# A change to a kernel

A Trainium2 kernel in raw Bass. Each change is traced through the code before it is run; then its result is given, and at the end why.

## The inputs

From the reference program:

~~~python
kernel_name = 'mk_flamingo_gated_d2_seqx_r8_37bc33'
~~~

The reference program's inputs, by name, type and shape:

~~~text
x: float32 [2, 512, 128]
ctx_768: float32 [2, 154, 96]
g_xattn: float32 [2]
g_ffn: float32 [2]
L0_xattn_Wq: float32 [128, 128]
L0_xattn_bq: float32 [128]
L0_xattn_Wk: float32 [96, 128]
L0_xattn_bk: float32 [128]
L0_xattn_Wv: float32 [96, 128]
L0_xattn_bv: float32 [128]
L0_xattn_W1: float32 [128, 256]
L0_xattn_b1: float32 [256]
L0_xattn_W2: float32 [256, 128]
L0_xattn_b2: float32 [128]
L0_ffn_w_gate: int32 [384, 128]
L0_ffn_w_up: int32 [384, 128]
L0_ffn_w_down: int32 [128, 384]
L1_xattn_Wq: float32 [128, 128]
L1_xattn_bq: float32 [128]
L1_xattn_Wk: float32 [96, 128]
L1_xattn_bk: float32 [128]
L1_xattn_Wv: float32 [96, 128]
L1_xattn_bv: float32 [128]
L1_xattn_Wo: float32 [128, 128]
L1_xattn_bo: float32 [128]
L1_ffn_Ws: float32 [128, 8]
L1_ffn_bs: float32 [8]
L1_ffn_Wg: float32 [8, 128, 344]
L1_ffn_Wu: float32 [8, 128, 344]
L1_ffn_Wd: float32 [8, 344, 128]
~~~

## The kernel

This version passes the check below. Parts that the changes do not touch are left out, as marked.

~~~python
import concourse.bass as bass
from concourse import mybir
from contextlib import ExitStack
import numpy as np
F32 = mybir.dt.float32
F32R = mybir.dt.float32r
I32 = mybir.dt.int32
U32 = mybir.dt.uint32
ALU = mybir.AluOpType
ACT = mybir.ActivationFunctionType
AX = mybir.AxisListType
B, T, D = 2, 512, 128
QT = T // 128
S, C = 154, 96
H, DH = 16, 8
G, J = 4, 4
SM = 128
SR = S - SM
KB = 160
HID = 2 * D
FH = 384
E, EF = 8, 344
FP = 352
ET = E * FP // 128
CHUNK = 384
CHUNKS = -(-ET * 128 // CHUNK)
RING = 4
SCALE = DH ** -0.5
CLAMP = 10000.0
FLOOR = 80.0
DEQ = 1.0 / 127.0
EPS = 1e-5
A_BANK, E_BANK, PV_BANK, TR_BANK, G_BANK = (0, 1), (2, 3), 4, 5, (6, 7)
def units():
    return [(l, b, j) for l in range(2) for b in range(B) for j in range(J)]
SKEW = {
    "tensor": {},
    "vector": {"shift": -1.6, "share": 1.0, "values": -3.0, "up": 0.5},
# ... lines 39 to 41 left out
EXPERTS = 21.8
SPLITS = 3.0
TILE = 3.0
CHAIN = 2.2
def schedule():
    first = {(0, 0): 0, (0, 1): 4, (1, 0): 12, (1, 1): 16}
    out = []
    def put(at, *steps, every=CHAIN):
        for n, step in enumerate(steps):
            out.append((at + n * every, step))
    put(-30, ("norm", 0, 0), ("normed", 0, 0), ("turn", 0, 0), ("query", 0, 0))
    put(2.5, ("norm", 0, 1), ("normed", 0, 1), ("turn", 0, 1), ("query", 0, 1))
    for u, (l, b, j) in enumerate(units()):
        slot = 8 * (first[l, b] + j)
        put(slot, *[("scan", u, k) for k in range(2 * QT)], every=1)
        put(slot + 8 + 1.5, ("shift", u))
        put(slot + 16 + 0.1, *[("exps", u, t) for t in range(5)], every=1)
        put(slot + 24 + 2.1, ("values", u))
        put(slot + 32 + 5.1, ("share", u))
    for b in range(B):
        put(8 * (first[0, b] + 8) - 1.7, ("join", 0, b), ("mlp_up", b, 0), ("mlp_up", b, 1), ("mlp_down", b),
            ("norm", 1, b), ("normed", 1, b), ("turn", 1, b), ("ffn_up", b, 0), ("ffn_up", b, 1),
            ("ffn_up", b, 2), ("ffn_down", b), ("norm", 2, b), ("normed", 2, b), ("turn", 2, b), ("query", 1, b))
        put(8 * (first[1, b] + 8) - 1.7, ("join", 1, b), ("out_proj", b), ("norm", 3, b), ("normed", 3, b),
            ("turn", 3, b), ("route", b))
    put(8 * 9.8, *[("split", n) for n in range(3 * CHUNKS)], every=SPLITS)
    for b in range(B):
        put(8 * (first[1, b] + 8) - 1.7 + 6.5 * CHAIN, ("comb", b))
    for n in range(B * ET):
        at = 8 * EXPERTS + n * TILE
        put(at, ("up", n))
        put(at + TILE * 1.5, ("weigh", n))
        put(at + TILE * 2.1, ("down", n))
    for b in range(B):
        put(8 * EXPERTS + ((b + 1) * ET + 3.2) * TILE, ("finish", b))
    return out
def experts_of(t):
    parts = []
    for row in range(4):
        e = hidden_block(t, row)[0]
        if parts and parts[-1][0] == e:
            parts[-1] = (e, parts[-1][1], 32 * row + 32)
        else:
            parts.append((e, 32 * row, 32 * row + 32))
    return parts
def hidden_block(t, row):
    turned = (row + 1) % 4 if t % 11 == 8 else row
    return divmod(4 * t + turned, FP // 32)
def ordered(timed, engine):
    skew = SKEW[engine]
    return [step for _, step in sorted(timed, key=lambda x: x[0] + skew.get(x[1][0], 0))]
def turns(steps, users):
    out, n = {}, 0
    for step in steps:
        if step[0] in users:
            out[step] = n
            n += users[step[0]]
    return out
def flamingo(nc, a, comb_rows, out):
    TIMED = schedule()
    STEPS = ordered(TIMED, "tensor")
    UNITS = units()
    SETUP = [("keys", 0), ("values_in", 0), ("values_in", 1), ("keys", 1)]
    g_turn = turns(SETUP + STEPS, {"keys": 1, "values_in": 1, "query": 1, "mlp_up": 1, "mlp_down": 1,
                                   "ffn_up": 2, "ffn_down": 1, "out_proj": 1, "route": 1})
    tr_turn = turns(STEPS, {"shift": 1, "share": 1, "join": 1, "turn": 1, "comb": 1, "finish": 1})
    norm_no = turns(STEPS, {"norm": 1})
    join_no = turns(STEPS, {"join": 1})
    ctx = ExitStack()
    with ctx:
        def sb(name, shape, dt=F32):
            return ctx.enter_context(nc.sbuf_tensor(name, shape, dt))
        def sem(name):
            return ctx.enter_context(nc.semaphore(name))
# ... lines 116 to 122 left out
        q_st = [sb("q_st0", [128, B, J, T], F32R), sb("q_st1", [128, B, J, T], F32R)]
        k_st = [sb("k_st0", [128, J, B, G * KB], F32R), sb("k_st1", [128, J, B, G * KB], F32R)]
        v_main = sb("v_main", [128, 2, B, H, DH + 1])
        is_rest = sb("is_rest", [128, 1])
        v_rest = sb("v_rest", [128, 2, B, J, 128])
        ex = sb("ex", [128, 2, 5, T])
# ... lines 129 to 133 left out
        ctx_t = sb("ctx_t", [C + 1, B, KB])
        head_mask = sb("head_mask", [128, G])
        ctx_r = sb("ctx_r", [C + 1, B, G, 32])
        wk = sb("wk", [C + 1, 2, D])
        wv = sb("wv", [C + 1, 2, D])
        wq = sb("wq", [128, 2, D])
        bq = sb("bq", [128, 2])
        w1 = sb("w1", [128, HID])
        b1 = sb("b1", [128, 2])
        w2 = sb("w2", [128, 2, D])
        wo = sb("wo", [128, D])
        bias_out = sb("bias_out", [128, 2, D])
        f_w = sb("f_w", [128, 3, FH])
        ident = sb("ident", [128, 128])
        iota = sb("iota", [128, E])
        bs = sb("bs", [128, E])
        ws = sb("ws", [128, E])
        raw = sb("raw", [128, 4, CHUNK])
        f_int = raw[:].rearrange("p n f -> p (n f)")[:, 0:3 * FH].bitcast(I32).rearrange("p (n f) -> p n f", n=3)
# ... lines 153 to 160 left out
        gate_in = sb("gate_in", [128, 4])
        gate = sb("gate", [128, 4])
# ... lines 163 to 165 left out
        mhalf = sb("mhalf", [128, QT])
# ... lines 167 to 173 left out
        dl = sb("dl", [128, 3, QT])
        tw = sb("tw", [128, 2, QT])
        pick = sb("pick", [128, 2, QT, E])
        comb = sb("comb", [128, B, QT, E])
        ps = ctx.enter_context(nc.psum_tensor("ps", [128, 8, 512], F32))
        KW = B * KB
        set_up = [ex[:, l, :, :].rearrange("p t c -> p (t c)") for l in range(2)]
        k_hi = [set_up[l][:, 0:KW] for l in range(2)]
        k_lo = [set_up[l][:, KW:2 * KW] for l in range(2)]
        k_rows = [set_up[l][:, 2 * KW:2 * KW + J * KW].rearrange("p (j c) -> p j c", j=J) for l in range(2)]
        ld_ctx, ld_q, ld_const = (sem(n) for n in ("ld_ctx", "ld_q", "ld_const"))
        ld_x = [sem(f"ld_x{b}") for b in range(B)]
        ld_mlp, ld_ffn, ld_moe, ld_gate = (sem(n) for n in ("ld_mlp", "ld_ffn", "ld_moe", "ld_gate"))
        ld_raw = [sem(f"ld_raw{n}") for n in range(4)]
        zeroed = sem("zeroed")
        zeroed_rest = sem("zeroed_rest")
        ctx_ready = sem("ctx_ready")
        rows_one = sem("rows_one")
        k_hi_done = sem("k_hi_done")
        k_in = [sem(f"k_in{l}") for l in range(2)]
        k_ready = [sem(f"k_ready{l}") for l in range(2)]
        w_ready = sem("w_ready")
        tanh_done = sem("tanh_done")
# ... lines 197 to 200 left out
        g_full = [sem("g_full0"), sem("g_full1")]
# ... lines 202 to 207 left out
        var_done, rstd_done, xn_done = sem("var_done"), sem("rstd_done"), sem("xn_done")
        halves_hi, halves_done = sem("halves_hi"), sem("halves_done")
        biased = sem("biased")
# ... lines 211 to 224 left out
        def g_bank(turn):
            return ps[:, G_BANK[turn % 2], :]
        def wait_g_free(eng, turn):
            if turn >= 2:
                eng.wait_ge(g_read[turn % 2], turn // 2)
        def wait_g_full(eng, turn):
            eng.wait_ge(g_full[turn % 2], turn // 2 + 1)
        def wait_g_read(eng, turn):
            eng.wait_ge(g_read[turn % 2], turn // 2 + 1)
        tr = ps[:, TR_BANK, :]
        def w_lo(w, first, last):
            base = (0, 0, ET * 128)[w]
            if w == 1 or w == 2 and first >= 6 * CHUNK:
                return room[1][:, base - 6 * CHUNK * (w == 2) + first:base - 6 * CHUNK * (w == 2) + last]
            return room[0][:, base + first:base + last]
        def halves(n):
            w, c = n // CHUNKS, n % CHUNKS
            first, last = c * CHUNK, min((c + 1) * CHUNK, ET * 128)
            return w_hi[w][:, first:last], w_lo(w, first, last)
        Y_BANK = (PV_BANK, G_BANK[0])
        G_TURNS = 1 + max(g_turn.values())
        def last_tile_of(e):
            return max(t for t in range(ET) if e in [part[0] for part in experts_of(t)])
        def stack_keys(engine, l, j):
            for first, to, width in ((0, 0, SM), (SM, G * SM, 32)):
                keys = k_rows[l][:, j, :].rearrange("p (b c) -> p b c", b=B)[:, :, first:first + width]
                last = engine.tensor_tensor(
                    k_st[l][:, j, :, to:to + G * width].rearrange("p b (g c) -> p b g c", g=G),
                    keys.unsqueeze(2).broadcast_to([128, B, G, width]),
                    head_mask[:].unsqueeze(1).unsqueeze(3).broadcast_to([128, B, G, width]), ALU.mult)
            return last
        LAST = len(UNITS)
        block = ctx.enter_context(nc.Block())
        @block.sync
        def _(sp):
            sp.dma_start(x[:, 0:QT, :], a["x"][0]).then_inc(ld_x[0], 16)
            sp.dma_start(ctx_t[0:C, :, 0:S], a["ctx_t"]).then_inc(ld_ctx, 16)
            sp.dma_start(wk[:, :, :], a["wk"]).then_inc(ld_ctx, 16)
            sp.dma_start(wv[:, :, :], a["wv"]).then_inc(ld_ctx, 16)
            sp.dma_start(x[:, QT:2 * QT, :], a["x"][1]).then_inc(ld_x[1], 16)
            def load_keys(l):
                wait_g_read(sp, g_turn[("keys", l)])
                for r, src in enumerate((k_hi[l], k_hi[l], k_lo[l])):
                    sp.dma_start(k_rows[l][32 * r:32 * r + 32, :, :], src).then_inc(k_in[l], 16)
            load_keys(0)
            def load_raw(n):
                w, c = n // CHUNKS, n % CHUNKS
                last = min((c + 1) * CHUNK, ET * 128)
                sp.dma_start(raw[:, n % 4, 0:last - c * CHUNK], a["experts"][:, w, c * CHUNK:last])\
                    .then_inc(ld_raw[n % 4], 16)
            for step in STEPS:
                if step[0] == "split":
                    n = step[1]
                    if n == 0:
                        sp.wait_ge(w_ready, 2)
                        for m in range(3):
                            load_raw(m)
                    if n + 3 < 3 * CHUNKS:
                        if n >= 1:
                            sp.wait_ge(split_lo, n)
                        load_raw(n + 3)
                if step[0] == "query":
                    _, l, b = step
                    wait_g_read(sp, g_turn[step])
                    for r, src in enumerate((qk_hi, qk_lo, qk_hi)):
                        sp.dma_start(q_st[l][32 * r:32 * r + 32, b, :, :].bitcast(F32), src[:, b, :])\
                            .then_inc(q_in[l * B + b], 16)
                    if (l, b) == (0, 0):
                        load_keys(1)
            sp.wait_ge(e_full, 5 * (LAST - J))
            for n in range(B * E):
                b, e = n // E, n % E
                if e == 0:
                    sp.wait_ge(tr_read, tr_turn[("comb", b)] + 1)
                    sp.dma_start(comb_rows[b], comb_t[:, b, :]).then_inc(comb_out, 16)
                    sp.wait_ge(comb_out, 16 * (b + 1))
                if n >= RING:
                    before = n - RING
                    sp.wait_ge(weighed, before // E * ET + last_tile_of(before % E) + 1)
                sp.dma_start(comb_row[:, n % RING, :], comb_rows[b, e:e + 1, :].broadcast_to([128, T]))\
                    .then_inc(comb_in[n % RING], 16)
            for b in range(B):
                sp.wait_ge(tr_read, tr_turn[("finish", b)] + 1)
                sp.dma_start(out[b], x[:, b * QT:(b + 1) * QT, :]).then_inc(stored, 16)
            sp.wait_ge(stored, 16 * B)
        @block.gpsimd
        def _(pool):
            nc.gpsimd.memset(v_rest[:].bitcast(U32), 0).then_inc(zeroed_rest, 1)
            pool.wait_ge(zeroed_rest, 1)
            nc.gpsimd.memset(q_st[0][96:128, 1, :, :].bitcast(U32), 0).then_inc(zeroed_rest, 1)
            pool.wait_ge(zeroed_rest, 2)
            nc.gpsimd.memset(q_st[1][96:128, :, :, :].bitcast(U32), 0).then_inc(zeroed_rest, 1)
            links = [0]
            def link(ins):
                links[0] += 1
                ins.then_inc(pool_chain, 1)
                pool.wait_ge(pool_chain, links[0])
            pool.wait_ge(ld_const, 48)
            pool.wait_ge(rows_one, 1)
            pool.wait_ge(zeroed_rest, 3)
            for step in ordered(TIMED, "gpsimd"):
                if step[0] == "norm":
                    _, i, b = step
                    pool.wait_ge(var_done, norm_no[step] + 1)
                    link(nc.gpsimd.tensor_scalar(rstd[:, b, :], mv[:, b, :, 1], EPS, None, ALU.add))
                    nc.gpsimd.tensor_tensor(rstd[:, b, :], rstd[:, b, :], mhalf[:], ALU.pow).then_inc(rstd_done, 1)
                if step[0] == "normed":
                    _, i, b = step
                    if i in (0, 2):
                        pool.wait_ge(xn_done, norm_no[("norm", i, b)] + 1)
                        pool.wait_ge(w_ready, 1)
                        xb = x[:, b * QT:(b + 1) * QT, :]
                        nc.gpsimd.tensor_tensor(xb, xb, bias_out[:, i // 2:i // 2 + 1, :].broadcast_to([128, QT, D]),
                                                ALU.add).then_inc(biased, 1)
                    if (i, b) == (0, 1):
                        pool.wait_ge(k_in[1], 16 * 3)
                        pool.wait_ge(rows_one, 1)
                        for j in range(J):
                            stack_keys(nc.gpsimd, 1, j).then_inc(k_ready[1], 1)
                if step[0] == "split":
                    n = step[1]
                    pool.wait_ge(split_hi, n + 1)
                    if n == 0:
                        pool.wait_ge(e_full, 5 * B * J)
                    hi, lo = halves(n)
                    nc.gpsimd.tensor_tensor(lo, raw[:, n % 4, 0:lo.shape[1]], hi.bitcast(F32), ALU.subtract)\
                        .then_inc(split_lo, 1)
                if step[0] == "weigh":
                    n = step[1]
                    b, t = n // ET, n % ET
                    pool.wait_ge(e_hid, n + 1)
                    if n:
                        pool.wait_ge(weighed, n)
                    for e, first, last in experts_of(t):
                        if first:
                            link(ins)
                        m = b * E + e
                        pool.wait_ge(comb_in[m % RING], 16 * (m // RING + 1))
                        h = h_all[n % RING][first:last, :]
                        ins = nc.gpsimd.tensor_tensor(h, h, comb_row[first:last, m % RING, :], ALU.mult)
                    ins.then_inc(weighed, 1)
        @block.scalar
        def _(act):
            act.dma_start(ident[:], a["ident"]).then_inc(ld_const, 16)
            act.dma_start(head_mask[:], a["head_mask"]).then_inc(ld_const, 16)
            act.dma_start(is_rest[:], a["is_rest"]).then_inc(ld_const, 16)
            act.dma_start(wq[:], a["wq"]).then_inc(ld_q, 16)
            act.dma_start(bq[:], a["bq"]).then_inc(ld_q, 16)
            act.dma_start(gate_in[:], a["gates"]).then_inc(ld_gate, 16)
            act.dma_start(bias_out[:], a["bias_out"]).then_inc(ld_gate, 16)
            act.dma_start(w1[:], a["w1"]).then_inc(ld_mlp, 16)
            act.dma_start(b1[:], a["b1"]).then_inc(ld_mlp, 16)
            act.dma_start(w2[:], a["w2"]).then_inc(ld_mlp, 16)
            act.dma_start(f_int, a["f_int"]).then_inc(ld_ffn, 16)
            act.dma_start(wo[:], a["wo"]).then_inc(ld_moe, 16)
            act.dma_start(iota[:], a["iota"]).then_inc(ld_moe, 16)
            act.dma_start(bs[:], a["bs"]).then_inc(ld_moe, 16)
            act.dma_start(ws[:], a["ws"]).then_inc(ld_moe, 16)
            act.wait_ge(ld_gate, 32)
            nc.scalar.activation(gate[:], gate_in[:], ACT.Tanh).then_inc(tanh_done, 1)
            for step in SETUP:
                if step[0] == "keys":
# ... lines 387 to 389 left out
                    nc.scalar.activation(k_hi[l].bitcast(F32R), g_bank(turn)[:, 0:KW], ACT.Copy)\
                        .then_inc(k_hi_done, 1)
            ups = 0
            for step in ordered(TIMED, "scalar"):
                kind = step[0]
                if kind == "query":
# ... lines 396 to 400 left out
                    act.wait_ge(w_ready, 1)
                    nc.scalar.activation(qk_hi[:, b, :].bitcast(F32R), g_bank(turn), ACT.Identity,
                                         bias=bq[:, l:l + 1]).then_inc(q_hi_done, 1)
                elif kind == "shift":
                    u = step[1]
# ... lines 406 to 408 left out
                elif kind == "exps":
                    _, u, t = step
                    n = 5 * u + t
                    if t == 0 and u < 2:
                        act.wait_ge(k_ready[u], J)
# ... lines 414 to 489 left out
        def _(dve):
            links = [0]
            def link(ins):
                links[0] += 1
                ins.then_inc(chain, 1)
                dve.wait_ge(chain, links[0])
            nc.vector.memset(mhalf[:], -0.5)
            link(nc.vector.memset(ctx_t[:, :, S:KB], 0.0))
            link(nc.vector.memset(ctx_t[C:C + 1, :, 0:S], 1.0))
            dve.wait_ge(ld_ctx, 48)
            for b in range(B):
                last = nc.vector.tensor_copy(ctx_r[:, b, :, :],
                                             ctx_t[:, b, SM:KB].unsqueeze(1).broadcast_to([C + 1, G, 32]))
            last.then_inc(ctx_ready, 1)
            for l in range(2):
                last = nc.vector.memset(k_rows[l][96:128, :, :], 1.0)
            last.then_inc(rows_one, 1)
            nc.vector.memset(q_st[0][96:128, 0, :, :].bitcast(U32), 0)
            nc.vector.memset(v_main[:], 1.0).then_inc(zeroed, 1)
            dve.wait_ge(ld_q, 32)
            nc.vector.tensor_scalar(wq[:], wq[:], SCALE, None, ALU.mult)
            nc.vector.tensor_scalar(bq[:], bq[:], SCALE, None, ALU.mult)
            dve.wait_ge(tanh_done, 1)
            for l in range(2):
                last = nc.vector.tensor_scalar(bias_out[:, l, :], bias_out[:, l, :], gate[:, l:l + 1], None, ALU.mult)
            last.then_inc(w_ready, 1)
            for step in SETUP:
                turn = g_turn[step]
                wait_g_full(dve, turn)
                if step[0] == "keys":
                    l = step[1]
                    dve.wait_ge(k_hi_done, l + 1)
                    nc.vector.tensor_tensor(k_lo[l].bitcast(F32R), g_bank(turn)[:, 0:KW], k_hi[l],
                                            ALU.subtract).then_inc(g_read[turn % 2], 1)
                else:
                    b = step[1]
                    if b == 0:
                        dve.wait_ge(zeroed, 1)
                        dve.wait_ge(zeroed_rest, 3)
                        dve.wait_ge(ld_const, 48)
# ... lines 530 to 534 left out
                    bank = g_bank(turn)
# ... lines 536 to 545 left out
            def stack_layer_0():
                dve.wait_ge(ld_const, 48)
                dve.wait_ge(k_in[0], 16 * 3)
                dve.wait_ge(rows_one, 1)
                for j in range(J):
                    stack_keys(nc.vector, 0, j).then_inc(k_ready[0], 1)
                dve.wait_ge(ld_ffn, 16)
                nc.vector.tensor_scalar(f_w[:], f_int, DEQ, None, ALU.mult).then_inc(w_ready, 1)
            for step in ordered(TIMED, "vector"):
                kind = step[0]
                if kind == "norm":
# ... lines 557 to 585 left out
                elif kind == "query":
# ... lines 587 to 592 left out
                    if (l, b) == (0, 0):
                        stack_layer_0()
# ... lines 595 to 631 left out
                elif kind in ("mlp_down", "out_proj", "ffn_down"):
# ... lines 633 to 636 left out
                    if kind != "ffn_down":
                        norm_before = [s for s in STEPS if s[0] == "norm" and s[1] in (0, 2)]
                        dve.wait_ge(biased, norm_before.index(("norm", 2 * col, b)) + 1)
# ... lines 640 to 701 left out
        def _(pe):
            def mm(o, lhsT, rhs, start=True, stop=True):
                return nc.tensor.matmul(o, lhsT, rhs, start=start, stop=stop, skip_group_check=True)
            pe.wait_ge(ctx_ready, 1)
            for step in SETUP:
                turn = g_turn[step]
                wait_g_free(pe, turn)
                bank = g_bank(turn)
                if step[0] == "keys":
                    last = mm(bank[:, 0:KW], wk[:, step[1], :], ctx_t[:].rearrange("c b s -> c (b s)"))
                else:
                    b = step[1]
                    mm(bank[:, 0:2 * D], ctx_t[:, b, 0:SM], wv[:].rearrange("c l d -> c (l d)"))
                    last = mm(bank[:, 2 * D:4 * D], ctx_r[:, b, :, :].rearrange("c g k -> c (g k)"),
                              wv[:].rearrange("c l d -> c (l d)"))
                last.then_inc(g_full[turn % 2], 1)
            pe.wait_ge(ld_const, 48)
            for step in ordered(TIMED, "tensor"):
                kind = step[0]
                if kind == "turn":
                    _, i, b = step
                    turn = tr_turn[step]
                    pe.wait_ge(xn_done, norm_no[("norm", i, b)] + 1)
# ... lines 725 to 729 left out
                elif kind == "query":
# ... lines 731 to 733 left out
                    pe.wait_ge(w_ready, 1)
                    pe.wait_ge(tr_read, tr_turn[("turn", 2 * l, b)] + 1)
                    mm(g_bank(turn), wq[:, l, :], xt[:, b, :]).then_inc(g_full[turn % 2], 1)
                elif kind == "scan":
                    _, u, k = step
                    l, b, j = UNITS[u]
                    n = 2 * QT * u + k
                    if k == 0 and j == 0:
                        pe.wait_ge(q_in[l * B + b], 16 * 3)
                        if (l, b) == (0, 0):
                            pe.wait_ge(zeroed, 1)
                        else:
                            pe.wait_ge(zeroed_rest, 2 + l)
                    if k == 0 and b == 0:
                        pe.wait_ge(k_ready[l], j + 1)
                    if n >= 2:
                        pe.wait_ge(a_read, n - 1)
# ... lines 751 to 778 left out
                elif kind == "values":
                    u = step[1]
                    l, b, j = UNITS[u]
                    if l:
# ... lines 783 to 836 left out
                elif kind == "ffn_up":
                    _, b, f = step
                    turn = g_turn[step]
                    if f == 0:
                        pe.wait_ge(w_ready, 2)
# ... lines 842 to 915 left out
def kernel(**inputs):
# ... lines 917 to 925 left out
    head_mask = _np.zeros((128, G), _np.float32)
# ... lines 927 to 930 left out
    is_rest = (_np.arange(128) % 32 < SR).astype(_np.float32).reshape(128, 1)
    order = [hidden_block(t, r) for t in range(ET) for r in range(4)]
    def tiles(w):
        blocks = _np.pad(w, ((0, 0), (0, 0), (0, FP - EF))).reshape(E, D, FP // 32, 32)
        return _np.stack([blocks[e, :, n, :] for e, n in order], 1).reshape(D, ET * 128)
# ... lines 936 to 960 left out
    aps = {k: nc.dram_tensor(f"in_{k}", v.shape, _mybir.dt.from_np(v.dtype), kind="ExternalInput").ap()
           for k, v in arrays.items()}
    out = nc.dram_tensor("out", (B, 128, QT, D), _mybir.dt.float32, kind="ExternalOutput").ap()
    comb_rows = nc.dram_tensor("comb_rows", (B, E, T), _mybir.dt.float32, kind="Internal").ap()
# ... lines 965 to 968 left out
~~~

## The check

Each version is built for the chip and then run in the instruction-level simulator with its race detector on. The run must end, and the outputs must be finite and agree with the reference within bounds. A version can fail by a data race, a semaphore race, a deadlock, NaN or inf, wrong values, a read of memory that it has not written, or a refusal by the build. The simulator fills memory that was never written with NaN and refuses most reads of bytes that still belong to an earlier tile.

## Change 1, to the kernel above

~~~diff
--- before.py
+++ after.py
@@ -35,43 +35,56 @@
     return [(l, b, j) for l in range(2) for b in range(B) for j in range(J)]
 SKEW = {
     "tensor": {},
-    "vector": {"shift": -1.6, "share": 1.0, "values": -3.0, "up": 0.5},
+    "vector": {"keys": 2.0, "shift": -1.6, "share": 1.0, "values": -3.0, "up": 0.5},
     "scalar": {"shift": 0.5, "values": 1.2},
     "gpsimd": {},
 }
+FIRST = {(0, 0): 0, (0, 1): 4, (1, 0): 12, (1, 1): 16}
+AFTER = {"shift": 9.5, "exps": 16.1, "values": 26.1, "share": 37.1, "join": -1.7}
 EXPERTS = 21.8
+SPLIT_SLOT = 9.8
+KEYS1, VALUES_IN, GATES, FFN_W, STACK, STACK1 = 9, 12, 10, 45, -4, 25
+WEIGH, DOWN = 1.5, 2.1
 SPLITS = 3.0
 TILE = 3.0
 CHAIN = 2.2
 def schedule():
-    first = {(0, 0): 0, (0, 1): 4, (1, 0): 12, (1, 1): 16}
+    first = FIRST
     out = []
     def put(at, *steps, every=CHAIN):
         for n, step in enumerate(steps):
             out.append((at + n * every, step))
-    put(-30, ("norm", 0, 0), ("normed", 0, 0), ("turn", 0, 0), ("query", 0, 0))
-    put(2.5, ("norm", 0, 1), ("normed", 0, 1), ("turn", 0, 1), ("query", 0, 1))
+    put(-50, ("norm", 0, 0), ("keys", 0), ("normed", 0, 0), ("turn", 0, 0), ("query", 0, 0))
+    put(-30, ("norm", 0, 1), ("normed", 0, 1), ("turn", 0, 1), ("query", 0, 1))
+    put(-5, ("stack", 0, 0))
+    put(KEYS1, ("keys", 1))
+    put(VALUES_IN, ("values_in", 0), ("values_in", 1))
+    put(GATES, ("gates",), ("bias", 0, 0), ("bias", 0, 1))
+    put(FFN_W, ("ffn_w",))
+    for j in range(1, J):
+        put(8 * j + STACK, ("stack", 0, j))
+    put(STACK1, *[("stack", 1, j) for j in range(J)], every=5)
     for u, (l, b, j) in enumerate(units()):
         slot = 8 * (first[l, b] + j)
         put(slot, *[("scan", u, k) for k in range(2 * QT)], every=1)
-        put(slot + 8 + 1.5, ("shift", u))
-        put(slot + 16 + 0.1, *[("exps", u, t) for t in range(5)], every=1)
-        put(slot + 24 + 2.1, ("values", u))
-        put(slot + 32 + 5.1, ("share", u))
+        put(slot + AFTER["shift"], ("shift", u))
+        put(slot + AFTER["exps"], *[("exps", u, t) for t in range(5)], every=1)
+        put(slot + AFTER["values"], ("values", u))
+        put(slot + AFTER["share"], ("share", u))
     for b in range(B):
-        put(8 * (first[0, b] + 8) - 1.7, ("join", 0, b), ("mlp_up", b, 0), ("mlp_up", b, 1), ("mlp_down", b),
+        put(8 * (first[0, b] + 8) + AFTER["join"], ("join", 0, b), ("mlp_up", b, 0), ("mlp_up", b, 1), ("mlp_down", b),
             ("norm", 1, b), ("normed", 1, b), ("turn", 1, b), ("ffn_up", b, 0), ("ffn_up", b, 1),
-            ("ffn_up", b, 2), ("ffn_down", b), ("norm", 2, b), ("normed", 2, b), ("turn", 2, b), ("query", 1, b))
-        put(8 * (first[1, b] + 8) - 1.7, ("join", 1, b), ("out_proj", b), ("norm", 3, b), ("normed", 3, b),
+            ("ffn_up", b, 2), ("ffn_down", b), ("norm", 2, b), ("normed", 2, b), ("turn", 2, b), ("query", 1, b), ("bias", 2, b))
+        put(8 * (first[1, b] + 8) + AFTER["join"], ("join", 1, b), ("out_proj", b), ("norm", 3, b), ("normed", 3, b),
             ("turn", 3, b), ("route", b))
-    put(8 * 9.8, *[("split", n) for n in range(3 * CHUNKS)], every=SPLITS)
+    put(8 * SPLIT_SLOT, *[("split", n) for n in range(3 * CHUNKS)], every=SPLITS)
     for b in range(B):
-        put(8 * (first[1, b] + 8) - 1.7 + 6.5 * CHAIN, ("comb", b))
+        put(8 * (first[1, b] + 8) + AFTER["join"] + 6.5 * CHAIN, ("comb", b))
     for n in range(B * ET):
         at = 8 * EXPERTS + n * TILE
         put(at, ("up", n))
-        put(at + TILE * 1.5, ("weigh", n))
-        put(at + TILE * 2.1, ("down", n))
+        put(at + TILE * WEIGH, ("weigh", n))
+        put(at + TILE * DOWN, ("down", n))
     for b in range(B):
         put(8 * EXPERTS + ((b + 1) * ET + 3.2) * TILE, ("finish", b))
     return out
@@ -101,11 +114,11 @@
     TIMED = schedule()
     STEPS = ordered(TIMED, "tensor")
     UNITS = units()
-    SETUP = [("keys", 0), ("values_in", 0), ("values_in", 1), ("keys", 1)]
-    g_turn = turns(SETUP + STEPS, {"keys": 1, "values_in": 1, "query": 1, "mlp_up": 1, "mlp_down": 1,
+    g_turn = turns(STEPS, {"keys": 1, "values_in": 1, "query": 1, "mlp_up": 1, "mlp_down": 1,
                                    "ffn_up": 2, "ffn_down": 1, "out_proj": 1, "route": 1})
     tr_turn = turns(STEPS, {"shift": 1, "share": 1, "join": 1, "turn": 1, "comb": 1, "finish": 1})
     norm_no = turns(STEPS, {"norm": 1})
+    bias_no = turns(STEPS, {"bias": 1})
     join_no = turns(STEPS, {"join": 1})
     ctx = ExitStack()
     with ctx:
@@ -177,22 +190,24 @@
         comb = sb("comb", [128, B, QT, E])
         ps = ctx.enter_context(nc.psum_tensor("ps", [128, 8, 512], F32))
         KW = B * KB
-        set_up = [ex[:, l, :, :].rearrange("p t c -> p (t c)") for l in range(2)]
+        set_up = [ex[:, 0, :, :].rearrange("p t c -> p (t c)"),
+                  q_st[1][:].rearrange("p b j t -> p (b j t)").bitcast(F32)]
         k_hi = [set_up[l][:, 0:KW] for l in range(2)]
         k_lo = [set_up[l][:, KW:2 * KW] for l in range(2)]
         k_rows = [set_up[l][:, 2 * KW:2 * KW + J * KW].rearrange("p (j c) -> p j c", j=J) for l in range(2)]
-        ld_ctx, ld_q, ld_const = (sem(n) for n in ("ld_ctx", "ld_q", "ld_const"))
+        ld_ctx, ld_v, ld_q, ld_ident, ld_mask = (sem(f"ld_{n}") for n in ("ctx", "v", "q", "ident", "mask"))
         ld_x = [sem(f"ld_x{b}") for b in range(B)]
         ld_mlp, ld_ffn, ld_moe, ld_gate = (sem(n) for n in ("ld_mlp", "ld_ffn", "ld_moe", "ld_gate"))
         ld_raw = [sem(f"ld_raw{n}") for n in range(4)]
+        half_there = sem("half_there")
+        ctx_padded = sem("ctx_padded")
+        ctx_ready = sem("ctx_ready")
         zeroed = sem("zeroed")
-        zeroed_rest = sem("zeroed_rest")
-        ctx_ready = sem("ctx_ready")
-        rows_one = sem("rows_one")
+        rows_one = [sem(f"rows_one{l}") for l in range(2)]
         k_hi_done = sem("k_hi_done")
         k_in = [sem(f"k_in{l}") for l in range(2)]
         k_ready = [sem(f"k_ready{l}") for l in range(2)]
-        w_ready = sem("w_ready")
+        q_scaled, bias_scaled, f_ready = sem("q_scaled"), sem("bias_scaled"), sem("f_ready")
         tanh_done = sem("tanh_done")
         a_full, a_read = sem("a_full"), sem("a_read")
         e_full, e_read = sem("e_full"), sem("e_read")
@@ -260,13 +275,7 @@
             sp.dma_start(x[:, 0:QT, :], a["x"][0]).then_inc(ld_x[0], 16)
             sp.dma_start(ctx_t[0:C, :, 0:S], a["ctx_t"]).then_inc(ld_ctx, 16)
             sp.dma_start(wk[:, :, :], a["wk"]).then_inc(ld_ctx, 16)
-            sp.dma_start(wv[:, :, :], a["wv"]).then_inc(ld_ctx, 16)
             sp.dma_start(x[:, QT:2 * QT, :], a["x"][1]).then_inc(ld_x[1], 16)
-            def load_keys(l):
-                wait_g_read(sp, g_turn[("keys", l)])
-                for r, src in enumerate((k_hi[l], k_hi[l], k_lo[l])):
-                    sp.dma_start(k_rows[l][32 * r:32 * r + 32, :, :], src).then_inc(k_in[l], 16)
-            load_keys(0)
             def load_raw(n):
                 w, c = n // CHUNKS, n % CHUNKS
                 last = min((c + 1) * CHUNK, ET * 128)
@@ -276,21 +285,37 @@
                 if step[0] == "split":
                     n = step[1]
                     if n == 0:
-                        sp.wait_ge(w_ready, 2)
+                        sp.wait_ge(f_ready, 1)
                         for m in range(3):
                             load_raw(m)
                     if n + 3 < 3 * CHUNKS:
                         if n >= 1:
                             sp.wait_ge(split_lo, n)
                         load_raw(n + 3)
+                if step[0] == "keys":
+                    l = step[1]
+                    wait_g_read(sp, g_turn[step])
+                    for r, src in enumerate((k_hi[l], k_hi[l], k_lo[l])):
+                        sp.dma_start(k_rows[l][32 * r:32 * r + 32, :, :], src).then_inc(k_in[l], 16)
                 if step[0] == "query":
                     _, l, b = step
                     wait_g_read(sp, g_turn[step])
                     for r, src in enumerate((qk_hi, qk_lo, qk_hi)):
                         sp.dma_start(q_st[l][32 * r:32 * r + 32, b, :, :].bitcast(F32), src[:, b, :])\
                             .then_inc(q_in[l * B + b], 16)
-                    if (l, b) == (0, 0):
-                        load_keys(1)
+                    if (l, b) == (0, 1):
+                        sp.dma_start(wv[:], a["wv"]).then_inc(ld_v, 16)
+                        sp.dma_start(is_rest[:], a["is_rest"]).then_inc(ld_v, 16)
+                        sp.dma_start(gate_in[:], a["gates"]).then_inc(ld_gate, 16)
+                        sp.dma_start(bias_out[:], a["bias_out"]).then_inc(ld_gate, 16)
+                        sp.dma_start(f_int, a["f_int"]).then_inc(ld_ffn, 16)
+                        sp.dma_start(w1[:], a["w1"]).then_inc(ld_mlp, 16)
+                        sp.dma_start(b1[:], a["b1"]).then_inc(ld_mlp, 16)
+                        sp.dma_start(w2[:], a["w2"]).then_inc(ld_mlp, 16)
+                        sp.dma_start(wo[:], a["wo"]).then_inc(ld_moe, 16)
+                        sp.dma_start(iota[:], a["iota"]).then_inc(ld_moe, 16)
+                        sp.dma_start(bs[:], a["bs"]).then_inc(ld_moe, 16)
+                        sp.dma_start(ws[:], a["ws"]).then_inc(ld_moe, 16)
             sp.wait_ge(e_full, 5 * (LAST - J))
             for n in range(B * E):
                 b, e = n // E, n % E
@@ -309,38 +334,41 @@
             sp.wait_ge(stored, 16 * B)
         @block.gpsimd
         def _(pool):
-            nc.gpsimd.memset(v_rest[:].bitcast(U32), 0).then_inc(zeroed_rest, 1)
-            pool.wait_ge(zeroed_rest, 1)
-            nc.gpsimd.memset(q_st[0][96:128, 1, :, :].bitcast(U32), 0).then_inc(zeroed_rest, 1)
-            pool.wait_ge(zeroed_rest, 2)
-            nc.gpsimd.memset(q_st[1][96:128, :, :, :].bitcast(U32), 0).then_inc(zeroed_rest, 1)
+            nc.gpsimd.memset(q_st[0][96:128, :, :, :].bitcast(U32), 0).then_inc(zeroed, 1)
+            pool.wait_ge(zeroed, 1)
+            nc.gpsimd.memset(k_rows[1][96:128, :, :].bitcast(U32), 0x3F800000).then_inc(rows_one[1], 1)
             links = [0]
             def link(ins):
                 links[0] += 1
                 ins.then_inc(pool_chain, 1)
                 pool.wait_ge(pool_chain, links[0])
-            pool.wait_ge(ld_const, 48)
-            pool.wait_ge(rows_one, 1)
-            pool.wait_ge(zeroed_rest, 3)
+            pool.wait_ge(half_there, 1)
+            pool.wait_ge(rows_one[1], 1)
             for step in ordered(TIMED, "gpsimd"):
                 if step[0] == "norm":
                     _, i, b = step
                     pool.wait_ge(var_done, norm_no[step] + 1)
                     link(nc.gpsimd.tensor_scalar(rstd[:, b, :], mv[:, b, :, 1], EPS, None, ALU.add))
                     nc.gpsimd.tensor_tensor(rstd[:, b, :], rstd[:, b, :], mhalf[:], ALU.pow).then_inc(rstd_done, 1)
-                if step[0] == "normed":
+                    if (i, b) == (0, 0):
+                        nc.gpsimd.memset(v_rest[:], 0.0).then_inc(zeroed, 1)
+                if step[0] == "bias":
                     _, i, b = step
-                    if i in (0, 2):
-                        pool.wait_ge(xn_done, norm_no[("norm", i, b)] + 1)
-                        pool.wait_ge(w_ready, 1)
-                        xb = x[:, b * QT:(b + 1) * QT, :]
-                        nc.gpsimd.tensor_tensor(xb, xb, bias_out[:, i // 2:i // 2 + 1, :].broadcast_to([128, QT, D]),
-                                                ALU.add).then_inc(biased, 1)
-                    if (i, b) == (0, 1):
+                    pool.wait_ge(xn_done, norm_no[("norm", i, b)] + 1)
+                    pool.wait_ge(bias_scaled, 1)
+                    xb = x[:, b * QT:(b + 1) * QT, :]
+                    nc.gpsimd.tensor_tensor(xb, xb, bias_out[:, i // 2:i // 2 + 1, :].broadcast_to([128, QT, D]),
+                                            ALU.add).then_inc(biased, 1)
+                if step[0] == "stack" and step[1] == 1:
+                    j = step[2]
+                    if j == 0:
                         pool.wait_ge(k_in[1], 16 * 3)
-                        pool.wait_ge(rows_one, 1)
-                        for j in range(J):
-                            stack_keys(nc.gpsimd, 1, j).then_inc(k_ready[1], 1)
+                        pool.wait_ge(ld_mask, 16)
+                    stack_keys(nc.gpsimd, 1, j).then_inc(k_ready[1], 1)
+                    if j == J - 1:
+                        pool.wait_ge(k_ready[1], J)
+                        nc.gpsimd.memset(q_st[1][96:128, :, :, :].bitcast(U32), 0).then_inc(zeroed, 1)
+                        pool.wait_ge(zeroed, 3)
                 if step[0] == "split":
                     n = step[1]
                     pool.wait_ge(split_hi, n + 1)
@@ -365,40 +393,30 @@
                     ins.then_inc(weighed, 1)
         @block.scalar
         def _(act):
-            act.dma_start(ident[:], a["ident"]).then_inc(ld_const, 16)
-            act.dma_start(head_mask[:], a["head_mask"]).then_inc(ld_const, 16)
-            act.dma_start(is_rest[:], a["is_rest"]).then_inc(ld_const, 16)
+            act.dma_start(ident[:], a["ident"]).then_inc(ld_ident, 16)
             act.dma_start(wq[:], a["wq"]).then_inc(ld_q, 16)
             act.dma_start(bq[:], a["bq"]).then_inc(ld_q, 16)
-            act.dma_start(gate_in[:], a["gates"]).then_inc(ld_gate, 16)
-            act.dma_start(bias_out[:], a["bias_out"]).then_inc(ld_gate, 16)
-            act.dma_start(w1[:], a["w1"]).then_inc(ld_mlp, 16)
-            act.dma_start(b1[:], a["b1"]).then_inc(ld_mlp, 16)
-            act.dma_start(w2[:], a["w2"]).then_inc(ld_mlp, 16)
-            act.dma_start(f_int, a["f_int"]).then_inc(ld_ffn, 16)
-            act.dma_start(wo[:], a["wo"]).then_inc(ld_moe, 16)
-            act.dma_start(iota[:], a["iota"]).then_inc(ld_moe, 16)
-            act.dma_start(bs[:], a["bs"]).then_inc(ld_moe, 16)
-            act.dma_start(ws[:], a["ws"]).then_inc(ld_moe, 16)
-            act.wait_ge(ld_gate, 32)
-            nc.scalar.activation(gate[:], gate_in[:], ACT.Tanh).then_inc(tanh_done, 1)
-            for step in SETUP:
-                if step[0] == "keys":
-                    l = step[1]
-                    turn = g_turn[step]
-                    wait_g_full(act, turn)
-                    nc.scalar.activation(k_hi[l].bitcast(F32R), g_bank(turn)[:, 0:KW], ACT.Copy)\
-                        .then_inc(k_hi_done, 1)
+            act.dma_start(head_mask[:], a["head_mask"]).then_inc(ld_mask, 16)
+            act.wait_ge(half_there, 1)
+            nc.scalar.activation(dl[:, 1, :], mhalf[:], ACT.Exp)
             ups = 0
             for step in ordered(TIMED, "scalar"):
                 kind = step[0]
-                if kind == "query":
+                if kind == "keys":
+                    l = step[1]
+                    turn = g_turn[step]
+                    wait_g_full(act, turn)
+                    nc.scalar.copy(k_hi[l].bitcast(F32R), g_bank(turn)[:, 0:KW]).then_inc(k_hi_done, 1)
+                elif kind == "gates":
+                    act.wait_ge(ld_gate, 32)
+                    nc.scalar.activation(gate[:], gate_in[:], ACT.Tanh).then_inc(tanh_done, 1)
+                elif kind == "query":
                     _, l, b = step
                     turn = g_turn[step]
                     wait_g_full(act, turn)
                     if l:
                         act.wait_ge(q_in[b], 16 * 3)
-                    act.wait_ge(w_ready, 1)
+                    act.wait_ge(q_scaled, 1)
                     nc.scalar.activation(qk_hi[:, b, :].bitcast(F32R), g_bank(turn), ACT.Identity,
                                          bias=bq[:, l:l + 1]).then_inc(q_hi_done, 1)
                 elif kind == "shift":
@@ -409,8 +427,8 @@
                 elif kind == "exps":
                     _, u, t = step
                     n = 5 * u + t
-                    if t == 0 and u < 2:
-                        act.wait_ge(k_ready[u], J)
+                    if t == 0 and u == 0:
+                        act.wait_ge(k_ready[0], J)
                     if t == 0 and u >= 2:
                         act.wait_ge(pv_full, u - 1)
                     act.wait_ge(e_full, n + 1)
@@ -493,45 +511,47 @@
                 links[0] += 1
                 ins.then_inc(chain, 1)
                 dve.wait_ge(chain, links[0])
-            nc.vector.memset(mhalf[:], -0.5)
+            nc.vector.memset(mhalf[:], -0.5).then_inc(half_there, 1)
             link(nc.vector.memset(ctx_t[:, :, S:KB], 0.0))
-            link(nc.vector.memset(ctx_t[C:C + 1, :, 0:S], 1.0))
-            dve.wait_ge(ld_ctx, 48)
-            for b in range(B):
-                last = nc.vector.tensor_copy(ctx_r[:, b, :, :],
-                                             ctx_t[:, b, SM:KB].unsqueeze(1).broadcast_to([C + 1, G, 32]))
-            last.then_inc(ctx_ready, 1)
-            for l in range(2):
-                last = nc.vector.memset(k_rows[l][96:128, :, :], 1.0)
-            last.then_inc(rows_one, 1)
-            nc.vector.memset(q_st[0][96:128, 0, :, :].bitcast(U32), 0)
-            nc.vector.memset(v_main[:], 1.0).then_inc(zeroed, 1)
+            nc.vector.memset(ctx_t[C:C + 1, :, 0:S], 1.0).then_inc(ctx_padded, 1)
+            nc.vector.memset(k_rows[0][96:128, :, :], 1.0).then_inc(rows_one[0], 1)
             dve.wait_ge(ld_q, 32)
             nc.vector.tensor_scalar(wq[:], wq[:], SCALE, None, ALU.mult)
-            nc.vector.tensor_scalar(bq[:], bq[:], SCALE, None, ALU.mult)
-            dve.wait_ge(tanh_done, 1)
-            for l in range(2):
-                last = nc.vector.tensor_scalar(bias_out[:, l, :], bias_out[:, l, :], gate[:, l:l + 1], None, ALU.mult)
-            last.then_inc(w_ready, 1)
-            for step in SETUP:
-                turn = g_turn[step]
-                wait_g_full(dve, turn)
-                if step[0] == "keys":
+            nc.vector.tensor_scalar(bq[:], bq[:], SCALE, None, ALU.mult).then_inc(q_scaled, 1)
+            for step in ordered(TIMED, "vector"):
+                kind = step[0]
+                if kind == "keys":
                     l = step[1]
+                    turn = g_turn[step]
                     dve.wait_ge(k_hi_done, l + 1)
                     nc.vector.tensor_tensor(k_lo[l].bitcast(F32R), g_bank(turn)[:, 0:KW], k_hi[l],
                                             ALU.subtract).then_inc(g_read[turn % 2], 1)
-                else:
-                    b = step[1]
+                elif kind == "stack" and step[1] == 0:
+                    j = step[2]
+                    if j == 0:
+                        dve.wait_ge(ld_mask, 16)
+                        dve.wait_ge(k_in[0], 16 * 3)
+                        dve.wait_ge(rows_one[0], 1)
+                    stack_keys(nc.vector, 0, j).then_inc(k_ready[0], 1)
+                elif kind == "values_in":
+                    b = step[1]
+                    turn = g_turn[step]
                     if b == 0:
-                        dve.wait_ge(zeroed, 1)
-                        dve.wait_ge(zeroed_rest, 3)
-                        dve.wait_ge(ld_const, 48)
+                        dve.wait_ge(ctx_padded, 1)
+                        dve.wait_ge(ld_ctx, 32)
+                        for n in range(B):
+                            last = nc.vector.tensor_copy(ctx_r[:, n, :, :],
+                                                         ctx_t[:, n, SM:KB].unsqueeze(1).broadcast_to([C + 1, G, 32]))
+                        last.then_inc(ctx_ready, 1)
+                        link(nc.vector.memset(v_main[:], 1.0))
+                        dve.wait_ge(zeroed, 2)
+                        dve.wait_ge(ld_v, 32)
                         for g in range(G):
                             rows = slice(32 * g, 32 * g + 32)
                             nc.vector.tensor_copy(
                                 v_rest[rows, :, :, :, 32 * g + DH].rearrange("p l b j -> p (l b j)"),
                                 is_rest[rows, :].broadcast_to([32, 2 * B * J]))
+                    wait_g_full(dve, turn)
                     bank = g_bank(turn)
                     nc.vector.tensor_copy(v_main[:, :, b, :, 0:DH],
                                           bank[:, 0:2 * D].rearrange("p (l h d) -> p l h d", l=2, h=H))
@@ -543,17 +563,16 @@
                                 v_rest[rows, l, b, :, 32 * g:32 * g + DH],
                                 bank[rows, first:first + 32].rearrange("p (j d) -> p j d", j=J))
                     last.then_inc(g_read[turn % 2], 1)
-            def stack_layer_0():
-                dve.wait_ge(ld_const, 48)
-                dve.wait_ge(k_in[0], 16 * 3)
-                dve.wait_ge(rows_one, 1)
-                for j in range(J):
-                    stack_keys(nc.vector, 0, j).then_inc(k_ready[0], 1)
-                dve.wait_ge(ld_ffn, 16)
-                nc.vector.tensor_scalar(f_w[:], f_int, DEQ, None, ALU.mult).then_inc(w_ready, 1)
-            for step in ordered(TIMED, "vector"):
-                kind = step[0]
-                if kind == "norm":
+                elif kind == "gates":
+                    dve.wait_ge(tanh_done, 1)
+                    for l in range(2):
+                        last = nc.vector.tensor_scalar(bias_out[:, l, :], bias_out[:, l, :], gate[:, l:l + 1], None,
+                                                       ALU.mult)
+                    last.then_inc(bias_scaled, 1)
+                elif kind == "ffn_w":
+                    dve.wait_ge(ld_ffn, 16)
+                    nc.vector.tensor_scalar(f_w[:], f_int, DEQ, None, ALU.mult).then_inc(f_ready, 1)
+                elif kind == "norm":
                     _, i, b = step
                     if i == 0:
                         dve.wait_ge(ld_x[b], 16)
@@ -590,8 +609,6 @@
                     nc.vector.scalar_tensor_tensor(qk_lo[:, b, :].bitcast(F32R), g_bank(turn), bq[:, l:l + 1],
                                                    qk_hi[:, b, :], ALU.add, ALU.subtract)\
                         .then_inc(g_read[turn % 2], 1)
-                    if (l, b) == (0, 0):
-                        stack_layer_0()
                 elif kind == "scan":
                     _, u, k = step
                     n = 2 * QT * u + k
@@ -635,8 +652,7 @@
                     wait_g_full(dve, turn)
                     col = {"mlp_down": 0, "out_proj": 1, "ffn_down": 2}[kind]
                     if kind != "ffn_down":
-                        norm_before = [s for s in STEPS if s[0] == "norm" and s[1] in (0, 2)]
-                        dve.wait_ge(biased, norm_before.index(("norm", 2 * col, b)) + 1)
+                        dve.wait_ge(biased, bias_no[("bias", 2 * col, b)] + 1)
                     xb = x[:, b * QT:(b + 1) * QT, :].rearrange("p q d -> p (q d)")
                     nc.vector.scalar_tensor_tensor(xb, g_bank(turn), gate[:, col:col + 1], xb, ALU.mult, ALU.add)\
                         .then_inc(g_read[turn % 2], 1)
@@ -702,25 +718,31 @@
         def _(pe):
             def mm(o, lhsT, rhs, start=True, stop=True):
                 return nc.tensor.matmul(o, lhsT, rhs, start=start, stop=stop, skip_group_check=True)
-            pe.wait_ge(ctx_ready, 1)
-            for step in SETUP:
-                turn = g_turn[step]
-                wait_g_free(pe, turn)
-                bank = g_bank(turn)
-                if step[0] == "keys":
-                    last = mm(bank[:, 0:KW], wk[:, step[1], :], ctx_t[:].rearrange("c b s -> c (b s)"))
-                else:
-                    b = step[1]
-                    mm(bank[:, 0:2 * D], ctx_t[:, b, 0:SM], wv[:].rearrange("c l d -> c (l d)"))
-                    last = mm(bank[:, 2 * D:4 * D], ctx_r[:, b, :, :].rearrange("c g k -> c (g k)"),
-                              wv[:].rearrange("c l d -> c (l d)"))
-                last.then_inc(g_full[turn % 2], 1)
-            pe.wait_ge(ld_const, 48)
             for step in ordered(TIMED, "tensor"):
                 kind = step[0]
-                if kind == "turn":
+                if kind == "keys":
+                    turn = g_turn[step]
+                    if step[1] == 0:
+                        pe.wait_ge(ctx_padded, 1)
+                        pe.wait_ge(ld_ctx, 32)
+                    wait_g_free(pe, turn)
+                    mm(g_bank(turn)[:, 0:KW], wk[:, step[1], :], ctx_t[:].rearrange("c b s -> c (b s)"))\
+                        .then_inc(g_full[turn % 2], 1)
+                elif kind == "values_in":
+                    b = step[1]
+                    turn = g_turn[step]
+                    pe.wait_ge(ctx_ready, 1)
+                    pe.wait_ge(ld_v, 32)
+                    wait_g_free(pe, turn)
+                    bank = g_bank(turn)
+                    mm(bank[:, 0:2 * D], ctx_t[:, b, 0:SM], wv[:].rearrange("c l d -> c (l d)"))
+                    mm(bank[:, 2 * D:4 * D], ctx_r[:, b, :, :].rearrange("c g k -> c (g k)"),
+                       wv[:].rearrange("c l d -> c (l d)")).then_inc(g_full[turn % 2], 1)
+                elif kind == "turn":
                     _, i, b = step
                     turn = tr_turn[step]
+                    if turn == 0:
+                        pe.wait_ge(ld_ident, 16)
                     pe.wait_ge(xn_done, norm_no[("norm", i, b)] + 1)
                     if turn:
                         pe.wait_ge(tr_read, turn)
@@ -731,7 +753,7 @@
                     _, l, b = step
                     turn = g_turn[step]
                     wait_g_free(pe, turn)
-                    pe.wait_ge(w_ready, 1)
+                    pe.wait_ge(q_scaled, 1)
                     pe.wait_ge(tr_read, tr_turn[("turn", 2 * l, b)] + 1)
                     mm(g_bank(turn), wq[:, l, :], xt[:, b, :]).then_inc(g_full[turn % 2], 1)
                 elif kind == "scan":
@@ -740,10 +762,7 @@
                     n = 2 * QT * u + k
                     if k == 0 and j == 0:
                         pe.wait_ge(q_in[l * B + b], 16 * 3)
-                        if (l, b) == (0, 0):
-                            pe.wait_ge(zeroed, 1)
-                        else:
-                            pe.wait_ge(zeroed_rest, 2 + l)
+                        pe.wait_ge(zeroed, 1 + 2 * l)
                     if k == 0 and b == 0:
                         pe.wait_ge(k_ready[l], j + 1)
                     if n >= 2:
@@ -779,6 +798,8 @@
                 elif kind == "values":
                     u = step[1]
                     l, b, j = UNITS[u]
+                    if l == 0 and j == 0:
+                        wait_g_read(pe, g_turn[("values_in", b)])
                     if l:
                         pe.wait_ge(clamped, u - B * J + 1)
                     else:
@@ -838,7 +859,7 @@
                     _, b, f = step
                     turn = g_turn[step]
                     if f == 0:
-                        pe.wait_ge(w_ready, 2)
+                        pe.wait_ge(f_ready, 1)
                         pe.wait_ge(tr_read, tr_turn[("turn", 1, b)] + 1)
                     for n in range(2):
                         wait_g_free(pe, turn + n)
~~~

### Trace

1. The diff, in order.
   - Schedule: keys, values_in, gates, bias, ffn_w and stack become timed steps; `"keys": 2.0` skew on the vector order.
   - `g_turn` no longer counts SETUP; `bias_no` is new.
   - `set_up[1]` moves from `ex[:,1]` to `q_st[1]`; semaphores are split or renamed.
   - SP: key loads per step; most weight loads move behind query (0,1).
   - Pool: `zeroed` 1, 2, 3; `rows_one[1]`; bias step; stack of layer 1.
   - ACT: Exp into `dl[:,1,:]`; keys and gates as steps; exps wait only `k_ready[0]`.
   - DVE: keys, stack 0, values_in, gates and ffn_w as steps.
   - PE: the same for keys and values_in; new `zeroed` and `wait_g_read` waits.

2. G turns. Tensor times: keys0 -47.8, query00 -41.2, query01 -23.4, keys1 9, values_in 12 and 14.2. Turns are 0, 1, 2, 3, 4, 5. DVE meets them at -45.8, -41.2, -23.4, 11, 12, 14.2, so the order agrees. Turn 5 needs `g_read[1]` ≥ 2, given by query00 and keys1, both earlier on DVE. DVE keys drops `wait_g_full`, but `k_hi_done` ≥ l+1 comes from ACT after ACT's own `wait_g_full`. Closed.

3. Do `k_hi`, `k_lo` and `k_rows` of layer 1 fit in `q_st[1]`, and who overwrites them? KW = 320, so the words are 0:320, 320:640, 640:1920 of 4096. The query (1,0) DMA writes partitions 0:96, words 0:2048. It needs xn of norm (2,0), which needs `rstd_done` from Pool, and Pool passes `wait_ge(k_ready[1], J)` and `wait_ge(zeroed, 3)` at about 40, long before norm (2,0) at 86.5. PE layer 1 scans wait for `zeroed` 1 + 2 = 3. Ordered.

4. Are the `zeroed` values ambiguous? Value 1 is q_st[0], and Pool waits for it. Value 2 is v_rest, after norm (0,0). Value 3 is q_st[1], issued after `k_ready[1]` ≥ 4, whose increments are later Pool instructions. DVE's `zeroed` ≥ 2 needs v_rest, whose memset precedes linked Pool work for norm (0,1). Nothing fails here.

5. Values_in at 12: PE waits for `ctx_ready`, which DVE gives in its own step at 12 before its `wait_g_full`. DVE needs only scans up to time 11 and keys1 at 11, which ACT serves at 9. ACT gates at 10 needs `ld_gate`; SP issues that after query01, before its keys1 step. No cycle.

6. New owner of `ex[:,0]`. It holds `k_rows[0]` (words 640:1920 of 2560), read by `stack_keys(nc.vector, 0, j)`. ACT guards it with
   `if t == 0 and u == 0: act.wait_ge(k_ready[0], J)`, J = 4. Formerly DVE issued all four stacks right after query (0,0), before any scan. Now they are at -5, then `8 * j + STACK` with STACK = -4: 4, 12 and 20. ACT's exps (0,0) is at 0 + 16.1. Thus ACT stops at 16.1 until DVE reaches its step at 20. Can DVE get there while ACT is stopped?

7. DVE's list before stack (0,3), which has no skew: unit 2 scans (slot 16) at 16, 17, 18, 19. Scan (2,4) ties at 20 but was put later, and the sort is stable, so stack (0,3) comes first. The last scan needed is (2,3), n = 8·2+3 = 19. It consumes the result that PE's scan (2,3) writes to an A bank.

8. PE's list, no skew: scan (2,0) 16, exps (0,0) 16.1, scan (2,1) 17, exps (0,1) 17.1, scan (2,2) 18, exps (0,2) 18.1, scan (2,3) 19. Exps tiles use `E_BANK` (2, 3), two banks. One tile is T = 512 fp32, a whole 2 KiB bank. Tile n = 0 goes to one bank, n = 1 to the other, and n = 2 needs the first back. The PE exps body and its `e_read` wait are left out; with two banks and one tile per bank, n = 2 must wait for one `e_read`, as scan's printed `a_read` ≥ n - 1 does with its two banks. That release follows ACT's exps (0,0), since ACT waits `e_full` and reads the bank into `ex`.

9. The circle by hand:
   - PE at exps (0,2), 18.1, waits for `e_read` ≥ 1.
   - ACT at exps (0,0) waits for `k_ready[0]` ≥ 4; the value is 3 (stacks at -5, 4, 12).
   - DVE at scan (2,3), 19, waits for the 20th `a_full`; the value is 19.
   - PE issues scan (2,3) only after exps (0,2).
   
   Each engine waits in its own program order, so timing cannot release it. The Trainium skill's big-picture page says each engine has its own instruction stream and they synchronise only through semaphores.

10. Could another instruction give the fourth `k_ready[0]`? Its printed increments are only DVE's layer 0 stacks; Pool increments `k_ready[1]`. Could PE skip the wait? Then tile 2 would overwrite an unread E bank. Could DVE skip scan (2,3)? PE's `a_read` ≥ n - 1 per scan needs one release per scan. The circle stands.

11. Is it right that the old code was free of this? Its `stack_layer_0()` came at DVE's query (0,0), time about -23, so `k_ready[0]` was 4 before 16.1. Its u = 1 wait had Pool's early stacks. The change of position alone makes the cycle.

12. Remaining places. Bias: `biased` counts follow `bias_no`, with bias (0,0) and (0,1) at 12.2 and 14.4, before mlp_down. `f_w` at 45 is before ffn_up, and SP's raw loads wait for `f_ready`. ACT's warm-up writes `dl[:,1,:]` from `mhalf` after `half_there`; later ACT increments precede any route work. PE's values step waits for values_in, and `ident`, `wq` and `head_mask` each have a wait before first use.

13. Forecast: the first stop is a deadlock among ACT (`k_ready[0]` ≥ 4), DVE (scan 19) and PE (exps 2), on every schedule. It rests on the omitted PE wait for `e_read`, which the two E banks make necessary. No earlier race or refusal was found.

Verdict before the run: it deadlocks (chance of passing: 7 in 100).

### Result

The version deadlocked.

~~~text
DeadlockException: Deadlock detected!
simulate(): machine quiescent with 40 timeline(s) still parked — deadlock:
  core 0 I-1263: parked on SemWait { wait: SyncWait { sync_type: semaphore, id: 130, ant_name: Some("a_full"), wait_mode: sem_ge_imm, wait_value: Some(20), wait_reg: None }, receive_overhead_ns: 7 }
  core 0 I-213: parked on SemWait { wait: SyncWait { sync_type: semaphore, id: 150, ant_name: Some("var_done"), wait_mode: sem_ge_imm, wait_value: Some(3), wait_reg: None }, receive_overhead_ns: 35 }
  core 0 I-2242: parked on SemWait { wait: SyncWait { sync_type: semaphore, id: 133, ant_name: Some("e_read"), wait_mode: sem_ge_imm, wait_value: Some(1), wait_reg: None }, receive_overhead_ns: 29 }
[cut]
~~~

## Trying a fix

Steps 6 to 9 found it: I-1263 is DVE on `a_full` ≥ 20, I-2242 is PE on `e_read` ≥ 1; ACT's `k_ready[0]` wait is cut. `STACK = -4` sets it off. Layer 0's last stack must precede exps at 16.1; -9 puts it at 15.

~~~diff
--- before.py
+++ after.py
@@ -44,5 +44,5 @@
 EXPERTS = 21.8
 SPLIT_SLOT = 9.8
-KEYS1, VALUES_IN, GATES, FFN_W, STACK, STACK1 = 9, 12, 10, 45, -4, 25
+KEYS1, VALUES_IN, GATES, FFN_W, STACK, STACK1 = 9, 12, 10, 45, -9, 25
 WEIGH, DOWN = 1.5, 2.1
 SPLITS = 3.0
~~~

DVE's later layer 0 stacks move to -1, 7 and 15. The last needs only scans before 15, which PE issues before its first exps, so `k_ready[0]` reaches 4 without anything behind ACT's wait. Stack (0,0) at -5 still leads, and each stack precedes PE's matching scan. No semaphore count or buffer changes. The remaining risk is a fault in the later units or in layer 1 that the deadlock hid; the printed waits there look ordered. Chance of passing: 86 in 100.

The patched version passed the check.

The run bears out the cause: the stack's place alone closed the circle, and no second fault showed in the check. It was not run on a chip. The patch cures the fault and gives up five units of the stacks' spread. "must precede exps at 16.1" is too strict: before scan (2,3) at 19 suffices. "needs only scans before 15" omits keys, values_in, gates and shift. The bodies of DVE's scan and shift are left out; that they need nothing behind ACT's wait follows from the failing run, in which DVE got as far as scan (2,3). The stacks' spacing of 8 could shrink instead (not tried).

## Why change 1 failed

The deciding rule is from the code: each engine takes its steps in sorted order, so a wait must not hold back the step that releases it. I-213, with `var_done` ≥ 3, is Pool at norm (1,0), held up behind the stopped DVE (the lines that raise `var_done` are left out).

A chip would likely hang too (not run): the Trainium skill's big-picture page has engines with their own streams, synchronised only by semaphores.

The trace in hindsight. Steps 6 to 9 decided it, and their numbers recount correctly. Step 5 is false in "DVE needs only scans up to time 11 and keys1 at 11": before 12 DVE also has stacks at -5 and 4, a shift at 7.9 and gates at 10, which waits for `tanh_done`. Its finding of no cycle there survives: the failing run left DVE parked later, at scan (2,3).

Step 8's list of PE's steps omits shift (1) at 17.5; PE passed it, since it is parked at the `e_read` wait. Step 8 inferred that left-out wait, and the message confirms it with value 1. The patched version passed, which agrees with step 13's finding of no earlier race or refusal.

To carry over. When work is spread along a timed schedule, check for each wait that the step which releases it can be reached without anything that the waiting engine does after the wait. The depth of the rings decides how far the other engines can run past a stopped one.
